# A change to a kernel

A Trainium2 kernel in Tile for eight cores. Each change is traced through the code before it is run; then its result is given, and at the end why.

## The inputs

From the reference program:

~~~python
kernel_name = 'mk_decoder_postln_d1_seqx_r8_ff77a2'
~~~

The reference program's inputs, by name, type and shape, before any split over the cores:

~~~text
x: bfloat16 [128, 64, 128]
ctx_1024: bfloat16 [128, 64, 128]
L0_attn_W_in: bfloat16 [384, 128]
L0_attn_W_out: bfloat16 [128, 128]
L0_attn_ln_g: bfloat16 [128]
L0_attn_ln_b: bfloat16 [128]
L0_xattn_ln1_g: bfloat16 [128]
L0_xattn_ln1_b: bfloat16 [128]
L0_xattn_ln2_g: bfloat16 [128]
L0_xattn_ln2_b: bfloat16 [128]
L0_xattn_Wq: bfloat16 [128, 1024]
L0_xattn_Wkv: bfloat16 [128, 2048]
L0_xattn_Wo: bfloat16 [1024, 128]
L0_ffn_W1: bfloat16 [8, 128, 512]
L0_ffn_b1: bfloat16 [8, 512]
L0_ffn_W2: bfloat16 [8, 512, 128]
L0_ffn_b2: bfloat16 [8, 128]
L0_ffn_Wg: bfloat16 [128, 8]
L0_ffn_bg: bfloat16 [8]
~~~

## The kernel

This version passes the check below. Lines that stand in the diff are not repeated here, as marked.

~~~python
import numpy as np
import ml_dtypes
from concourse import mybir
FP = mybir.dt.float32
BF = mybir.dt.bfloat16
AF = mybir.ActivationFunctionType
ALU = mybir.AluOpType
AX = mybir.AxisListType
# ... lines 9 to 14 stand in the diff
    return {"x": (ax, None, None), "ctx_1024": (ax, None, None)}
def kernel(tc, ins, outs):
    with tc.nc.allow_low_precision(reason="bf16 matmul operands"):
        _body(tc, ins, outs)
def _tables():
    inv = 1.0 / 10000.0 ** (np.arange(0, 64, 2, dtype=np.float32) / 64)
    fr = np.arange(64, dtype=np.float32)[:, None] * inv[None, :]
    fr = np.repeat(fr, 2, axis=-1)
    cs = np.concatenate([np.cos(fr), np.sin(fr)], axis=1)
# ... lines 24 to 30 stand in the diff
        s[j, j, :] = 1.0
    return s.reshape(16, 2048).astype(ml_dtypes.bfloat16)
def _body(tc, ins, outs):
    nc = tc.nc
    V, S, G, T = nc.vector, nc.scalar, nc.gpsimd, nc.tensor
    tab_d = nc.inline_tensor(_tables(), name="tab_const")
    sel_d = nc.inline_tensor(_sel(), name="sel_const")
    with (
        tc.sbuf_pool(name="const", bufs=1) as cp,
# ... lines 40 to 116 stand in the diff
                V.bn_aggr(mv[:, i, :], st[:])
# ... lines 118 to 202 stand in the diff
                pd = pb.tile([128, 4, 128], FP, name="b")
                for k in range(4):
                    c = 4 * half + k
                    T.matmul(pe[:, k, :], lhsT=qT[0:64, c, :], rhs=kT[0:64, c, :], start=True, stop=True)
# ... lines 207 to 292 stand in the diff
        def router(bi):
# ... lines 294 to 301 stand in the diff
            for w in range(nb):
                V.max(out=m8[:, w, :], in_=lg[:, w, :])
            df = wp.tile([128, 4], FP, name="df")
            V.tensor_tensor(df[:, 0:nb], m8[:, 0:nb, 0], m8[:, 0:nb, 1], op=ALU.subtract)
            th = wp.tile([128, 4], FP, name="th")
            S.activation(th[:, 0:nb], df[:, 0:nb], AF.Tanh, scale=0.5)
            g2 = wp.tile([128, 4], FP, name="g2")
            V.tensor_scalar(g2[:, 0:nb], th[:, 0:nb], scalar1=-0.5, scalar2=0.5, op0=ALU.mult, op1=ALU.add)
            eq = wp.tile([128, 4, 8], FP, name="eq")
            ge = wp.tile([128, 4, 8], FP, name="ge")
            def bc(ap):
                return ap.unsqueeze(2).to_broadcast([128, nb, 8])
            V.tensor_tensor(eq[:, 0:nb], lg[:, 0:nb], bc(m8[:, 0:nb, 0]), op=ALU.is_equal)
            V.tensor_tensor(ge[:, 0:nb], lg[:, 0:nb], bc(m8[:, 0:nb, 1]), op=ALU.is_ge)
            V.tensor_tensor(eq[:, 0:nb], eq[:, 0:nb], bc(th[:, 0:nb]), op=ALU.mult)
            V.tensor_tensor(eq[:, 0:nb], eq[:, 0:nb], bc(g2[:, 0:nb]), op=ALU.add)
            V.tensor_tensor(gates[:, t0:t0 + nb, :], eq[:, 0:nb], ge[:, 0:nb], op=ALU.mult)
            gb = wp.tile([128, 4, 8], BF, name="gb")
            V.tensor_copy(gb[:, 0:nb], gates[:, t0:t0 + nb, :])
            pgt = pm.tile([8, 4, 128], BF, name="m")
            for w in range(nb):
                T.transpose(pgt[:, w, :], gb[:, w, :], idn)
            gT = wp.tile([8, 4, 128], BF, name="gT")
            V.tensor_copy(gT[:, 0:nb], pgt[:, 0:nb])
# ... lines 326 to 351 stand in the diff
                        T.matmul(py[:, w, :], lhsT=hT[:, c, 0:n].rearrange("p (j w) -> p w j", w=nb)[:, w, :], rhs=w2[:, e, c, :], start=(c == 0), stop=(c == 3))
                for w in range(nb):
                    t = t0 + w
                    V.scalar_tensor_tensor(acc[:, t, :], in0=py[:, w, :], scalar=gates[:, t, e:e + 1], in1=acc[:, t, :], op0=ALU.mult, op1=ALU.add)
# ... lines 356 to 362 stand in the diff
            for i in range(nb):
                lnapply(V, X3[:, i, :], acc[:, t0 + i, :], mv[:, i, 0:1], rs[:, i:i + 1])
            every = cp.tile([128, 8, nb, 128], BF, name=f"every{bi}")
            with tc.collective(replica_groups=[list(range(8))], shared_outs=[every[:]], sems=1) as cc:
                (recv,) = cc.sems
                inc = cc.remote_dma_broadcast_einops(every[:], X3[:], remote_sem=recv, repeat="R p t f -> S p R t f")
# ... lines 369 to 394 stand in the diff
~~~

## The check

Each version is built for the chip and then run in the instruction-level simulator with its race detector on. The run must end, and the outputs must be finite and agree with the reference within bounds. A version can fail by a data race, a semaphore race, a deadlock, NaN or inf, wrong values, a read of memory that it has not written, or a refusal by the build. The simulator fills memory that was never written with NaN and refuses most reads of bytes that still belong to an earlier tile. Tile gives a tile its slot at its first write; tiles of one tag take their slots in the order in which the code first writes them, while other ready work may be reordered; a deadlock over slots is found when the kernel is built.

## Change 1, to the kernel above

~~~diff
--- before.py
+++ after.py
@@ -9,6 +9,7 @@
 NT = 8
 EPS = 1e-5
 TRUE_MAX = True
+V_ON_DVE = ()
 BLOCKS = [(0, 4), (4, 2), (6, 2)]
 def input_shard_spec():
     ax = ("core_a", "core_b", "hbm")
@@ -24,7 +25,10 @@
     cs = np.concatenate([cs, cs], axis=0)
     blk = np.kron(np.eye(2), np.ones((64, 64)))
     eye = np.eye(128)
-    return np.concatenate([eye, 2 * eye, blk, cs], axis=1).astype(ml_dtypes.bfloat16)
+    res = np.eye(128)
+    res[:, 127] = -1.0
+    res[127, :] = 0.0
+    return np.concatenate([eye, 2 * eye, blk, cs, res], axis=1).astype(ml_dtypes.bfloat16)
 def _sel():
     s = np.zeros((16, 16, 128), np.float32)
     for j in range(16):
@@ -40,77 +44,75 @@
         tc.sbuf_pool(name="w2", bufs=2) as wp,
         tc.sbuf_pool(name="w3", bufs=3) as wp3,
         tc.sbuf_pool(name="w6", bufs=6) as wp6,
-        tc.psum_pool(name="pb", bufs=4) as pb,
-        tc.psum_pool(name="pm", bufs=4) as pm,
+        tc.psum_pool(name="pb", bufs=5) as pb,
+        tc.psum_pool(name="pm", bufs=3) as pm,
     ):
         xv = ins["x"].rearrange("b s d -> (b s) d").rearrange("(t p) d -> p t d", p=128)
         cv = ins["ctx_1024"].rearrange("b s d -> (b s) d").rearrange("(t p) d -> p t d", p=128)
         X = cp.tile([128, NT, 128], BF, name="X")
         C = cp.tile([128, NT, 128], BF, name="C")
-        nc.sync.dma_start(out=X[:, 0:4, :], in_=xv[:, 0:4, :])
-        tab = cp.tile([128, 512], BF, name="tab")
+        nc.sync.dma_start(out=X[:, 0:2, :], in_=xv[:, 0:2, :])
+        tab = cp.tile([128, 640], BF, name="tab")
         nc.scalar.dma_start(out=tab[:], in_=tab_d[:, :])
         win = cp.tile([128, 3, 128], BF, name="win")
         nc.sync.dma_start(out=win[:], in_=ins["L0_attn_W_in"].rearrange("(c p) d -> p c d", p=128))
         vec = cp.tile([6, 128], BF, name="vec")
-        for i, n in enumerate(["L0_attn_ln_g", "L0_attn_ln_b", "L0_xattn_ln1_g", "L0_xattn_ln1_b", "L0_xattn_ln2_g", "L0_xattn_ln2_b"]):
+        for i, n in enumerate(["L0_attn_ln_g", "L0_attn_ln_b"]):
             nc.scalar.dma_start(out=vec[i:i + 1, :], in_=ins[n][:].unsqueeze(0))
-        nc.sync.dma_start(out=C[:, 0:4, :], in_=cv[:, 0:4, :])
-        wout = cp.tile([128, 128], BF, name="wout")
-        nc.sync.dma_start(out=wout[:], in_=ins["L0_attn_W_out"][:, :])
         wq = cp.tile([128, 1024], BF, name="wq")
         nc.sync.dma_start(out=wq[:], in_=ins["L0_xattn_Wq"][:, :])
         wkv = cp.tile([128, 2048], BF, name="wkv")
         nc.sync.dma_start(out=wkv[:], in_=ins["L0_xattn_Wkv"][:, :])
-        nc.sync.dma_start(out=X[:, 4:8, :], in_=xv[:, 4:8, :])
-        nc.sync.dma_start(out=C[:, 4:8, :], in_=cv[:, 4:8, :])
+        wout = cp.tile([128, 128], BF, name="wout")
+        nc.scalar.dma_start(out=wout[:], in_=ins["L0_attn_W_out"][:, :])
+        nc.sync.dma_start(out=C[:, 0:2, :], in_=cv[:, 0:2, :])
+        for i, n in enumerate(["L0_xattn_ln1_g", "L0_xattn_ln1_b", "L0_xattn_ln2_g", "L0_xattn_ln2_b"]):
+            nc.scalar.dma_start(out=vec[2 + i:3 + i, :], in_=ins[n][:].unsqueeze(0))
+        nc.sync.dma_start(out=X[:, 2:8, :], in_=xv[:, 2:8, :])
+        nc.sync.dma_start(out=C[:, 2:8, :], in_=cv[:, 2:8, :])
+        wo = cp.tile([128, 8, 128], BF, name="wo")
+        nc.sync.dma_start(out=wo[:], in_=ins["L0_xattn_Wo"].rearrange("(p c) d -> p c d", c=8))
         sel = cp.tile([16, 16, 128], BF, name="sel")
         nc.sync.dma_start(out=sel[:].rearrange("p a b -> p (a b)"), in_=sel_d[:, :])
-        wo = cp.tile([128, 8, 128], BF, name="wo")
-        nc.sync.dma_start(out=wo[:], in_=ins["L0_xattn_Wo"].rearrange("(p c) d -> p c d", c=8))
         wg = cp.tile([128, 8], BF, name="wg")
-        nc.sync.dma_start(out=wg[:], in_=ins["L0_ffn_Wg"][:, :])
-        bg = cp.tile([1, 8], BF, name="bg")
-        nc.sync.dma_start(out=bg[:], in_=ins["L0_ffn_bg"][:].unsqueeze(0))
+        nc.sync.dma_start(out=wg[0:127, :], in_=ins["L0_ffn_Wg"][0:127, :])
+        nc.sync.dma_start(out=wg[127:128, :], in_=ins["L0_ffn_bg"][:].unsqueeze(0))
+        wgl = cp.tile([127, 8], BF, name="wgl")
+        nc.sync.dma_start(out=wgl[:], in_=ins["L0_ffn_Wg"][127:128, :].to_broadcast([127, 8]))
         b2 = cp.tile([8, 128], BF, name="b2")
         nc.sync.dma_start(out=b2[:], in_=ins["L0_ffn_b2"][:, :])
-        b1r = cp.tile([8, 512], BF, name="b1r")
-        nc.sync.dma_start(out=b1r[:], in_=ins["L0_ffn_b1"][:, :])
         w1 = cp.tile([128, 8, 512], BF, name="w1")
-        nc.sync.dma_start(out=w1[:], in_=ins["L0_ffn_W1"].rearrange("e d f -> d e f"))
+        nc.sync.dma_start(out=w1[0:127], in_=ins["L0_ffn_W1"].rearrange("e d f -> d e f")[0:127])
+        nc.sync.dma_start(out=w1[127:128], in_=ins["L0_ffn_b1"][:, :].unsqueeze(0))
+        w1l = cp.tile([127, 8, 512], BF, name="w1l")
+        nc.sync.dma_start(out=w1l[:], in_=ins["L0_ffn_W1"].rearrange("e d f -> d e f")[127:128].to_broadcast([127, 8, 512]))
         w2 = cp.tile([128, 8, 4, 128], BF, name="w2")
         nc.sync.dma_start(out=w2[:], in_=ins["L0_ffn_W2"].rearrange("e (p c) d -> p e c d", c=4))
         idn, idn2, blk = tab[:, 0:128], tab[:, 128:256], tab[:, 256:384]
-        cos, sin = tab[:, 384:448], tab[:, 448:512]
+        cos, sin, res = tab[:, 384:448], tab[:, 448:512], tab[:, 512:640]
         nh = cp.tile([128, 16], FP, name="nh")
         V.memset(nh[:], -0.5)
-        one = cp.tile([1, 128], BF, name="one")
-        V.memset(one[:], 1.0)
-        NV = 4
+        ph = cp.tile([128, 4], FP, name="ph")
+        V.memset(ph[:], 0.5)
+        NV = 6
         Vt = cp.tile([128, NV, 16, 66], BF, name="Vt")
         V.memset(Vt[:, :, :, 64:66], 1.0)
+        X2T = cp.tile([128, NT * 128], BF, name="X2T")
+        G.memset(X2T[96:128, :], 1.0)
+        warm = cp.tile([128, 1], FP, name="warm")
+        S.activation(warm[:], nh[:, 0:1], AF.Exp)
         def rstd(out, var, n, eps=EPS):
             ve = wp6.tile([128, 16], FP, name="ve")
             V.tensor_scalar(ve[:, 0:n], var, scalar1=eps, scalar2=None, op0=ALU.add)
             G.tensor_tensor(out, ve[:, 0:n], nh[:, 0:n], op=ALU.pow)
-        pv = pm.tile([128, 8], BF, name="m")
-        T.transpose(pv[:, 0:6], vec[:], idn[0:6, 0:6])
         col = cp.tile([128, 6], FP, name="col")
-        V.tensor_copy(col[:], pv[:, 0:6])
-        pw = pm.tile([128, 512], BF, name="m")
-        for c in range(3):
-            T.transpose(pw[:, c * 128:(c + 1) * 128], win[:, c, :], idn)
         winT = cp.tile([128, 512], BF, name="winT")
-        V.tensor_copy(winT[:, 0:384], pw[:, 0:384])
-        wv4 = winT[:, 0:256].rearrange("p (q r) -> p q r", q=2)[:, :, 0:64].rearrange("p q (i two) -> p q i two", two=2)
-        rot4 = winT[:, 384:512].rearrange("p (q i two) -> p q i two", q=2, two=2)
-        V.tensor_scalar(rot4[:, :, :, 0], wv4[:, :, :, 1], scalar1=-1.0, scalar2=None, op0=ALU.mult)
-        V.tensor_copy(rot4[:, :, :, 1], wv4[:, :, :, 0])
         woutT = cp.tile([128, 128], BF, name="woutT")
         KVT = cp.tile([128, 16, 128], BF, name="KVT")
         X1 = cp.tile([128, NT, 128], BF, name="X1")
-        def stats4(src, n=4):
-            mv = wp3.tile([128, 4, 2], FP, name="mv")
+        Mt = cp.tile([128, 16, 128], BF, name="Mt")
+        def stats(src, n):
+            mv = wp6.tile([128, 4, 2], FP, name="mv")
             for i in range(n):
                 st = wp6.tile([128, 6], FP, name="st")
                 V.bn_stats(st[:], src(i))
@@ -118,85 +120,122 @@
             return mv
         def lnapply(eng, out, src, mean, rs):
             eng.tensor_scalar(out, src, scalar1=mean, scalar2=rs, op0=ALU.subtract, op1=ALU.mult)
-        def ctx_group(g):
-            mv = stats4(lambda i: C[:, 4 * g + i, :])
-            rs = wp3.tile([128, 4], FP, name="rsc")
-            rstd(rs[:], mv[:, :, 1], 4)
-            p = pm.tile([128, 4, 128], BF, name="m")
-            for i in range(4):
-                z = wp3.tile([128, 128], BF, name="zc")
-                lnapply(G, z[:], C[:, 4 * g + i, :], mv[:, i, 0:1], rs[:, i:i + 1])
-                T.transpose(p[:, i, :], z[:], idn)
-            S.activation(KVT[:, 8 * g:8 * g + 8, 0:64], p[:].rearrange("p t (b k) -> p (t b) k", b=2), AF.Identity, scale=col[:, 2:3], bias=col[:, 3:4])
-        def stage1(g):
-            mv = stats4(lambda i: X[:, 4 * g + i, :])
-            rs = wp3.tile([128, 4], FP, name="rsx")
-            rstd(rs[:], mv[:, :, 1], 4)
-            p = pm.tile([128, 4, 128], BF, name="m")
-            for i in range(4):
-                z = wp3.tile([128, 128], BF, name="zx")
-                lnapply(V, z[:], X[:, 4 * g + i, :], mv[:, i, 0:1], rs[:, i:i + 1])
-                T.transpose(p[:, i, :], z[:], idn)
-            xnT = wp.tile([128, 4, 128], BF, name="xnT")
+        def vec_cols(i0, n):
+            pv = pm.tile([128, 8], BF, name="m")
+            T.transpose(pv[:, 0:6], vec[:], idn[0:6, 0:6])
+            V.tensor_copy(col[:], pv[:, 0:6])
+        def win_prep():
+            pw = pm.tile([128, 512], BF, name="m")
+            for c in range(3):
+                T.transpose(pw[:, c * 128:(c + 1) * 128], win[:, c, :], idn)
+            V.tensor_copy(winT[:, 0:384], pw[:, 0:384])
+            wv4 = winT[:, 0:256].rearrange("p (q r) -> p q r", q=2)[:, :, 0:64].rearrange("p q (i two) -> p q i two", two=2)
+            rot4 = winT[:, 384:512].rearrange("p (q i two) -> p q i two", q=2, two=2)
+            V.tensor_scalar(rot4[:, :, :, 0], wv4[:, :, :, 1], scalar1=-1.0, scalar2=None, op0=ALU.mult)
+            V.tensor_copy(rot4[:, :, :, 1], wv4[:, :, :, 0])
+        def wout_prep():
+            pw2 = pm.tile([128, 128], BF, name="m")
+            T.transpose(pw2[:], wout[:], idn)
+            S.copy(woutT[:], pw2[:])
+        def stage1(g, first):
+            t0 = 2 * g
+            mv = stats(lambda i: X[:, t0 + i, :], 2)
+            rs = wp.tile([128, 2], FP, name="rsx")
+            rstd(rs[:], mv[:, 0:2, 1], 2)
+            mc = stats(lambda i: C[:, t0 + i, :], 2) if not first else None
+            yield
+            p = pm.tile([128, 2, 128], BF, name="m")
+            z = wp.tile([128, 2, 128], BF, name="zx")
+            for i in range(2):
+                lnapply(V if first else G, z[:, i, :], X[:, t0 + i, :], mv[:, i, 0:1], rs[:, i:i + 1])
+                T.transpose(p[:, i, :], z[:, i, :], idn)
+            if first:
+                vec_cols(0, 6)
+            xnT = wp.tile([128, 2, 128], BF, name="xnT")
             S.activation(xnT[:], p[:], AF.Identity, scale=col[:, 0:1], bias=col[:, 1:2])
-            qkv = wp.tile([128, 4, 512], BF, name="qkv")
-            ss = wp.tile([128, 4, 2], FP, name="ss")
-            for i in range(4):
+            if mc is None:
+                mc = stats(lambda i: C[:, t0 + i, :], 2)
+            yield
+            qkv = wp.tile([128, 2, 512], BF, name="qkv")
+            ss = wp.tile([128, 2, 2], FP, name="ss")
+            for i in range(2):
                 pq = pb.tile([128, 512], FP, name="b")
                 T.matmul(pq[:], lhsT=xnT[:, i, :], rhs=winT[:], start=True, stop=True)
                 S.copy(qkv[:, i, :], pq[:])
+            yield
+            for i in range(2):
                 for j in range(2):
-                    sq = wp3.tile([128, 128], BF, name="sq")
+                    sq = wp.tile([128, 128], BF, name="sq")
                     hv = qkv[:, i, j * 128:(j + 1) * 128]
                     V.tensor_tensor_reduce(out=sq[:], in0=hv, in1=hv, op0=ALU.mult, op1=ALU.add, scale=1.0, scalar=1e-6, accum_out=ss[:, i, j:j + 1])
-            rn = wp.tile([128, 4, 2], FP, name="rn")
-            G.tensor_tensor(rn[:].rearrange("p a b -> p (a b)"), ss[:].rearrange("p a b -> p (a b)"), nh[:, 0:8], op=ALU.pow)
+            rn = wp.tile([128, 2, 2], FP, name="rn")
             qk4 = qkv[:, :, 0:256].rearrange("p t (q r) -> p t q r", q=2)[:, :, :, 0:64]
-            t2 = wp.tile([128, 4, 2, 64], BF, name="t2")
+            t2 = wp.tile([128, 2, 2, 64], BF, name="t2")
             rt4 = qkv[:, :, 384:512].rearrange("p t (q r) -> p t q r", q=2)
-            for q in range(2):
-                V.tensor_tensor(t2[:, :, q, :], rt4[:, :, q, :], sin.unsqueeze(1).to_broadcast([128, 4, 64]), op=ALU.mult)
-                V.tensor_tensor(qk4[:, :, q, :], qk4[:, :, q, :], cos.unsqueeze(1).to_broadcast([128, 4, 64]), op=ALU.mult)
-                V.tensor_tensor(qk4[:, :, q, :], qk4[:, :, q, :], t2[:, :, q, :], op=ALU.add)
-            pa = pm.tile([128, 4, 128], FP, name="m")
-            py = pm.tile([128, 4, 128], BF, name="m")
-            for i in range(4):
-                kvp = wp3.tile([128, 128], BF, name="kvp")
+            if first:
+                G.tensor_tensor(rn[:].rearrange("p a b -> p (a b)"), ss[:].rearrange("p a b -> p (a b)"), nh[:, 0:4], op=ALU.pow)
+            E = V if first else G
+            for q in (1, 0):
+                E.tensor_tensor(t2[:, :, q, :], rt4[:, :, q, :], sin.unsqueeze(1).to_broadcast([128, 2, 64]), op=ALU.mult)
+                E.tensor_tensor(qk4[:, :, q, :], qk4[:, :, q, :], cos.unsqueeze(1).to_broadcast([128, 2, 64]), op=ALU.mult)
+                E.tensor_tensor(qk4[:, :, q, :], qk4[:, :, q, :], t2[:, :, q, :], op=ALU.add)
+            if not first:
+                G.tensor_tensor(rn[:].rearrange("p a b -> p (a b)"), ss[:].rearrange("p a b -> p (a b)"), nh[:, 0:4], op=ALU.pow)
+            yield
+            pa = pm.tile([128, 2, 128], FP, name="m")
+            for i in range(2):
+                kvp = wp.tile([128, 128], BF, name="kvp")
                 V.scalar_tensor_tensor(kvp[:], in0=qkv[:, i, 128:256], scalar=rn[:, i, 1:2], in1=qkv[:, i, 256:384], op0=ALU.mult, op1=ALU.mult)
                 T.matmul(pa[:, i, :], lhsT=blk, rhs=kvp[:], start=True, stop=True)
-            for i in range(4):
-                y = wp3.tile([128, 128], BF, name="y")
+            py = pm.tile([128, 2, 128], BF, name="m")
+            for i in range(2):
+                y = wp.tile([128, 128], BF, name="y")
                 V.scalar_tensor_tensor(y[:], in0=qkv[:, i, 0:128], scalar=rn[:, i, 0:1], in1=pa[:, i, :], op0=ALU.mult, op1=ALU.mult)
                 T.transpose(py[:, i, :], y[:], idn)
-            yT = wp.tile([128, 4, 128], BF, name="yT")
+            yT = wp.tile([128, 2, 128], BF, name="yT")
             S.copy(yT[:], py[:])
-            pu = pm.tile([128, 4, 128], FP, name="m")
-            for i in range(4):
+            yield
+            rc = wp.tile([128, 2], FP, name="rsc")
+            rstd(rc[:], mc[:, 0:2, 1], 2)
+            zc = wp.tile([128, 2, 128], BF, name="zc")
+            for i in range(2):
+                lnapply(G, zc[:, i, :], C[:, t0 + i, :], mc[:, i, 0:1], rc[:, i:i + 1])
+            pu = pm.tile([128, 2, 128], FP, name="m")
+            for i in range(2):
                 T.matmul(pu[:, i, :], lhsT=yT[:, i, :], rhs=woutT[:], start=True, stop=False)
-                T.matmul(pu[:, i, :], lhsT=idn2, rhs=X[:, 4 * g + i, :], start=False, stop=True)
-            mv2 = stats4(lambda i: pu[:, i, :])
-            ve2 = wp.tile([128, 2, 4], FP, name="ve2")
-            V.tensor_scalar(ve2[:, 0, :], mv2[:, :, 1], scalar1=EPS, scalar2=None, op0=ALU.add)
-            V.tensor_scalar(ve2[:, 1, :], mv2[:, :, 1], scalar1=1.0 + EPS, scalar2=EPS * EPS, op0=ALU.mult, op1=ALU.add)
-            rs2 = wp.tile([128, 2, 4], FP, name="rs2")
-            G.tensor_tensor(rs2[:].rearrange("p a b -> p (a b)"), ve2[:].rearrange("p a b -> p (a b)"), nh[:, 0:8], op=ALU.pow)
-            pl = pm.tile([128, 4, 128], BF, name="m")
-            for i in range(4):
-                zl = wp3.tile([128, 128], BF, name="zl")
+                T.matmul(pu[:, i, :], lhsT=idn2, rhs=X[:, t0 + i, :], start=False, stop=True)
+            mv2 = stats(lambda i: pu[:, i, :], 2)
+            ve2 = wp.tile([128, 2, 2], FP, name="ve2")
+            V.tensor_scalar(ve2[:, 0, :], mv2[:, 0:2, 1], scalar1=EPS, scalar2=None, op0=ALU.add)
+            V.tensor_scalar(ve2[:, 1, :], mv2[:, 0:2, 1], scalar1=1.0 + EPS, scalar2=EPS * EPS, op0=ALU.mult, op1=ALU.add)
+            rs2 = wp.tile([128, 2, 2], FP, name="rs2")
+            G.tensor_tensor(rs2[:].rearrange("p a b -> p (a b)"), ve2[:].rearrange("p a b -> p (a b)"), nh[:, 0:4], op=ALU.pow)
+            yield
+            pc = pm.tile([128, 2, 128], BF, name="m")
+            for i in range(2):
+                T.transpose(pc[:, i, :], zc[:, i, :], idn)
+            S.activation(KVT[:, 2 * t0:2 * t0 + 4, 0:64], pc[:].rearrange("p t (b k) -> p (t b) k", b=2), AF.Identity, scale=col[:, 2:3], bias=col[:, 3:4])
+            pl = pm.tile([128, 2, 128], BF, name="m")
+            for i in range(2):
+                zl = wp.tile([128, 128], BF, name="zl")
                 lnapply(V, zl[:], pu[:, i, :], mv2[:, i, 0:1], rs2[:, 1, i:i + 1])
                 T.transpose(pl[:, i, :], zl[:], idn)
-            S.activation(KVT[:, 8 * g:8 * g + 8, 64:128], pl[:].rearrange("p t (b k) -> p (t b) k", b=2), AF.Identity, scale=col[:, 4:5], bias=col[:, 5:6])
-            for i in range(4):
-                lnapply(V, X1[:, 4 * g + i, :], pu[:, i, :], mv2[:, i, 0:1], rs2[:, 0, i:i + 1])
-        Mt = cp.tile([128, 16, 128], BF, name="Mt")
+            S.activation(KVT[:, 2 * t0:2 * t0 + 4, 64:128], pl[:].rearrange("p t (b k) -> p (t b) k", b=2), AF.Identity, scale=col[:, 4:5], bias=col[:, 5:6])
+            yield
+            for i in range(2):
+                lnapply(V, X1[:, t0 + i, :], pu[:, i, :], mv2[:, i, 0:1], rs2[:, 0, i:i + 1])
+            yield
         def weights_m():
             qT = cp.tile([128, 8, 128], BF, name="qT")
             kT = cp.tile([128, 8, 128], BF, name="kT")
             for src, dst in ((wq, qT), (wkv, kT)):
-                p = pm.tile([128, 8, 128], BF, name="m")
-                for c in range(8):
-                    T.transpose(p[:, c, :], src[:, c * 128:(c + 1) * 128], idn)
-                V.tensor_copy(dst[:], p[:])
+                for half in range(2):
+                    p = pm.tile([128, 4, 128], BF, name="m")
+                    for c in range(4):
+                        cc = 4 * half + c
+                        T.transpose(p[:, c, :], src[:, cc * 128:(cc + 1) * 128], idn)
+                    S.copy(dst[:, 4 * half:4 * half + 4, :], p[:])
+                yield
             mv = Mt[:].rearrange("p (c two) d -> p c two d", two=2)
             for half in range(2):
                 pe = pb.tile([128, 4, 128], FP, name="b")
@@ -207,86 +246,96 @@
                     T.matmul(pd[:, k, :], lhsT=qT[64:128, c, :], rhs=kT[64:128, c, :], start=True, stop=True)
                 S.copy(mv[:, 4 * half:4 * half + 4, 0, :], pe[:])
                 S.copy(mv[:, 4 * half:4 * half + 4, 1, :], pd[:])
+                yield
         X2 = cp.tile([128, NT, 128], BF, name="X2")
-        X2T = cp.tile([128, NT * 128], BF, name="X2T")
         gates = cp.tile([128, NT, 8], FP, name="gates")
         acc = cp.tile([128, NT, 128], FP, name="acc")
-        OG = [(0, 6), (6, 5), (11, 5)]
-        state = {}
-        def xa_front(t):
-            QK = wp.tile([128, 2, 16, 64], BF, name="QK")
+        class Tile_:
+            pass
+        tiles = {}
+        def a_init(t):
+            st = Tile_()
+            st.QK = wp3.tile([128, 16, 2, 64], BF, name="QK")
+            if TRUE_MAX:
+                st.mx = wp3.tile([128, 16], FP, name="mx")
+            tiles[t] = st
+        def a_qk(t, i):
+            st = tiles[t]
             lT = KVT[:, 2 * t:2 * t + 2, 64:128]
-            for hh in range(4):
-                p = pb.tile([128, 4, 128], FP, name="b")
-                for h in range(4):
-                    T.matmul(p[:, h, :], lhsT=Mt[:, hh * 4 + h, :], rhs=lT, start=True, stop=True)
-                S.copy(QK[:, :, hh * 4:hh * 4 + 4, :].rearrange("p b h q -> p h b q"), p[:].rearrange("p h (b q) -> p h b q", b=2))
+            p = pb.tile([128, 4, 128], FP, name="b")
+            for h in range(4):
+                T.matmul(p[:, h, :], lhsT=Mt[:, i * 4 + h, :], rhs=lT, start=True, stop=True)
+            S.copy(st.QK[:, i * 4:i * 4 + 4].rearrange("p h b q -> p (h b q)"), p[:].rearrange("p h n -> p (h n)"))
+        def a_v(t, i):
+            b, n = i // 2, i % 2
+            vs = (2 * t + b) % NV
+            p = pb.tile([128, 512], FP, name="b")
+            T.matmul(p[:], lhsT=KVT[:, 2 * t + b, :], rhs=wkv[:, 1024 + n * 512:1024 + (n + 1) * 512], start=True, stop=True)
+            dst = Vt[:, vs, 8 * n:8 * n + 8, 0:64]
+            src = p[:].rearrange("p (h d) -> p h d", h=8)
+            if i in V_ON_DVE:
+                V.tensor_copy(dst, src)
+            else:
+                S.copy(dst, src)
+        def a_max(t, i):
+            st = tiles[t]
+            p = pb.tile([128, 4, 128], FP, name="b")
             for b in range(2):
-                vs = (2 * t + b) % NV
-                for n in range(2):
-                    pvv = pb.tile([128, 512], FP, name="b")
-                    T.matmul(pvv[:], lhsT=KVT[:, 2 * t + b, :], rhs=wkv[:, 1024 + n * 512:1024 + (n + 1) * 512], start=True, stop=True)
-                    dst = Vt[:, vs, 8 * n:8 * n + 8, 0:64]
-                    if b == 0 or n == 0:
-                        S.copy(dst, pvv[:].rearrange("p (h d) -> p h d", h=8))
-                    else:
-                        V.tensor_copy(dst, pvv[:].rearrange("p (h d) -> p h d", h=8))
-            if TRUE_MAX:
-                mx = wp.tile([128, 16], FP, name="mx")
+                for k in range(2):
+                    T.matmul(p[:, b * 2 + k, :], lhsT=st.QK[:, 4 * i + 2 * k:4 * i + 2 * k + 2, b, :], rhs=KVT[:, 2 * t + b, :], start=True, stop=True)
+            V.reduce_max(st.mx[:, 4 * i:4 * i + 4], p[:], axis=AX.X)
+        def a_maxT(t):
+            st = tiles[t]
+            nm = wp.tile([128, 16], BF, name="nm")
+            V.tensor_scalar(nm[:], st.mx[:], scalar1=-1.0, scalar2=None, op0=ALU.mult)
+            p = pm.tile([16, 128], BF, name="m")
+            T.transpose(p[:], nm[:], idn)
+            st.mT = wp3.tile([16, 128], BF, name="mT")
+            V.tensor_copy(st.mT[:], p[:])
+        def b_s(t, i):
+            st = tiles[t]
+            if i == 0:
+                st.PT = wp.tile([128, 4, 2, 4, 64], BF, name="PT")
+                st.On = wp.tile([128, 16, 64], BF, name="On")
+            p = pb.tile([128, 2, 4, 64], FP, name="b")
+            for b in range(2):
+                T.matmul(p[:, b], lhsT=KVT[:, 2 * t + b, :], rhs=st.QK[:, 4 * i:4 * i + 4, b, :], start=True, stop=not TRUE_MAX)
+                if TRUE_MAX:
+                    for k in range(2):
+                        T.matmul(p[:, b, 2 * k:2 * k + 2, :], lhsT=sel[:, i * 4 + b * 2 + k, :], rhs=st.mT[:], start=False, stop=(k == 1))
+            S.activation(st.PT[:, i].rearrange("p b h q -> p (b h q)"), p[:].rearrange("p b h q -> p (b h q)"), AF.Exp, scale=0.125)
+        def b_o(t, i):
+            st = tiles[t]
+            p = pm.tile([128, 4, 66], FP, name="m")
+            for h in range(4):
                 for b in range(2):
-                    for n in range(2):
-                        pmx = pb.tile([128, 4, 128], FP, name="b")
-                        for k in range(4):
-                            hp = 4 * n + k
-                            T.matmul(pmx[:, k, :], lhsT=QK[:, b, 2 * hp:2 * hp + 2, :], rhs=KVT[:, 2 * t + b, :], start=True, stop=True)
-                        V.reduce_max(mx[:, b * 8 + n * 4:b * 8 + n * 4 + 4], pmx[:], axis=AX.X)
-                nm = wp.tile([128, 16], BF, name="nm")
-                V.tensor_scalar(nm[:], mx[:], scalar1=-1.0, scalar2=None, op0=ALU.mult)
-                pmt = pm.tile([16, 128], BF, name="m")
-                T.transpose(pmt[:], nm[:], idn)
-                mT = wp.tile([16, 128], BF, name="mT")
-                V.tensor_copy(mT[:], pmt[:])
-            PT = []
-            for b in range(2):
-                qb = QK[:, b].rearrange("p h q -> p (h q)")
-                pt = wp6.tile([128, 16, 64], BF, name="pt")
-                for n in range(2):
-                    ps = pb.tile([128, 512], FP, name="b")
-                    T.matmul(ps[:], lhsT=KVT[:, 2 * t + b, :], rhs=qb[:, n * 512:(n + 1) * 512], start=True, stop=not TRUE_MAX)
-                    if TRUE_MAX:
-                        for k in range(4):
-                            T.matmul(ps[:, k * 128:(k + 1) * 128], lhsT=sel[:, b * 8 + n * 4 + k, :], rhs=mT[:], start=False, stop=(k == 3))
-                    S.activation(pt[:, 8 * n:8 * n + 8, :].rearrange("p h q -> p (h q)"), ps[:], AF.Exp, scale=0.125)
-                PT.append(pt)
-            state[t] = PT
-        def xa_back(t):
-            PT = state.pop(t)
-            On = wp.tile([128, 16, 64], BF, name="On")
-            for (h0, n) in OG:
-                p = pm.tile([128, 7, 66], FP, name="m")
-                for h in range(n):
-                    for b in range(2):
-                        T.matmul(p[64 * b:64 * b + 64, h, 0:65], lhsT=PT[b][:, h0 + h, :], rhs=Vt[:, (2 * t + b) % NV, h0 + h, 0:65], start=True, stop=True)
-                r = wp6.tile([128, 6], FP, name="r")
-                V.reciprocal(r[:, 0:n], p[:, 0:n, 64])
-                V.tensor_tensor(On[:, h0:h0 + n, :], p[:, 0:n, 0:64], r[:, 0:n].unsqueeze(2).to_broadcast([128, n, 64]), op=ALU.mult)
-            pt = pm.tile([128, 8, 128], BF, name="m")
-            Of = On[:].rearrange("p h d -> p (h d)").rearrange("p (j c) -> p c j", c=8)
-            for c in range(8):
-                T.transpose(pt[:, c, :], Of[:, c, :], idn)
-            OT = wp.tile([128, 8, 128], BF, name="OT")
-            V.tensor_copy(OT[:], pt[:])
-            pu = pm.tile([128, 128], FP, name="m")
-            for c in range(8):
-                T.matmul(pu[:], lhsT=OT[:, c, :], rhs=wo[:, c, :], start=(c == 0), stop=False)
-            T.matmul(pu[:], lhsT=idn, rhs=X1[:, t, :], start=False, stop=True)
-            mv = stats4(lambda i: pu[:], 1)
-            rs = wp3.tile([128, 1], FP, name="rso")
-            rstd(rs[:], mv[:, 0, 1:2], 1)
-            lnapply(V, X2[:, t, :], pu[:], mv[:, 0, 0:1], rs[:])
-            p2 = pm.tile([128, 128], BF, name="m")
-            T.transpose(p2[:], X2[:, t, :], idn)
-            V.tensor_copy(X2T[:, t * 128:(t + 1) * 128], p2[:])
+                    T.matmul(p[64 * b:64 * b + 64, h, 0:65], lhsT=st.PT[:, i, b, h, :], rhs=Vt[:, (2 * t + b) % NV, 4 * i + h, 0:65], start=True, stop=True)
+            r = wp.tile([128, 4], FP, name="r")
+            V.reciprocal(r[:], p[:, :, 64])
+            V.tensor_tensor(st.On[:, 4 * i:4 * i + 4, :], p[:, :, 0:64], r[:].unsqueeze(2).to_broadcast([128, 4, 64]), op=ALU.mult)
+        def c_piece(t, i):
+            st = tiles[t]
+            if i == 0:
+                pt = pm.tile([128, 8, 128], BF, name="m")
+                Of = st.On[:].rearrange("p h d -> p (h d)").rearrange("p (j c) -> p c j", c=8)
+                for c in range(8):
+                    T.transpose(pt[:, c, :], Of[:, c, :], idn)
+                st.OT = wp.tile([128, 8, 128], BF, name="OT")
+                V.tensor_copy(st.OT[:], pt[:])
+            elif i == 1:
+                st.pu = pm.tile([128, 128], FP, name="m")
+                for c in range(8):
+                    T.matmul(st.pu[:], lhsT=st.OT[:, c, :], rhs=wo[:, c, :], start=(c == 0), stop=False)
+                T.matmul(st.pu[:], lhsT=idn, rhs=X1[:, t, :], start=False, stop=True)
+                st.mv = stats(lambda _: st.pu[:], 1)
+                st.rs = wp.tile([128, 1], FP, name="rso")
+                rstd(st.rs[:], st.mv[:, 0, 1:2], 1)
+            elif i == 2:
+                lnapply(V, X2[:, t, :], st.pu[:], st.mv[:, 0, 0:1], st.rs[:])
+            else:
+                p2 = pm.tile([128, 128], BF, name="m")
+                T.transpose(p2[:], X2[:, t, :], idn)
+                V.tensor_copy(X2T[0:127, t * 128:(t + 1) * 128], p2[0:127, :])
         def toks(blkno, w):
             t0, nb = BLOCKS[blkno]
             return X2T[:, t0 * 128:(t0 + nb) * 128].rearrange("p (j w) -> p w j", w=nb)[:, w, :]
@@ -294,8 +343,7 @@
             t0, nb = BLOCKS[bi]
             pg = pm.tile([128, 4, 8], FP, name="m")
             for w in range(nb):
-                T.matmul(pg[:, w, :], lhsT=toks(bi, w), rhs=wg[:], start=True, stop=False)
-                T.matmul(pg[:, w, :], lhsT=one[:], rhs=bg[:], start=False, stop=True)
+                T.matmul(pg[:, w, :], lhsT=toks(bi, w), rhs=wg[:], start=True, stop=True)
             lg = wp.tile([128, 4, 8], FP, name="lg")
             V.tensor_copy(lg[:, 0:nb, :], pg[:, 0:nb, :])
             m8 = wp.tile([128, 4, 8], FP, name="m8")
@@ -326,26 +374,19 @@
             pz = pm.tile([128, 4, 128], FP, name="m")
             for w in range(nb):
                 T.matmul(pz[:, w, :], lhsT=gT[:, w, :], rhs=b2[:], start=True, stop=False)
-                T.matmul(pz[:, w, :], lhsT=toks(bi, w), rhs=idn, start=False, stop=True)
+                T.matmul(pz[:, w, :], lhsT=toks(bi, w), rhs=res, start=False, stop=True)
             V.tensor_copy(acc[:, t0:t0 + nb, :], pz[:, 0:nb])
-        b1c = cp.tile([128, 4, 8], FP, name="b1c")
-        def bias1():
-            p = pm.tile([128, 4, 8], BF, name="m")
-            b1v = b1r[:].rearrange("e (p c) -> e c p", c=4)
-            for c in range(4):
-                T.transpose(p[:, c, :], b1v[:, c, :], idn[0:8, 0:8])
-            V.tensor_copy(b1c[:], p[:])
         def ffn(bi):
             t0, nb = BLOCKS[bi]
             n = nb * 128
             rhs = X2T[:, t0 * 128:t0 * 128 + n]
             for e in range(8):
-                hT = wp3.tile([128, 4, 512], BF, name="hT")
+                hT = wp.tile([128, 4, 512], BF, name="hT")
                 w1e = w1[:, e, :].rearrange("p (j c) -> p c j", c=4)
                 for c in range(4):
                     p = pb.tile([128, 512], FP, name="b")
                     T.matmul(p[:, 0:n], lhsT=w1e[:, c, :], rhs=rhs, start=True, stop=True)
-                    S.activation(hT[:, c, 0:n], p[:, 0:n], AF.Gelu, bias=b1c[:, c, e:e + 1])
+                    S.activation(hT[:, c, 0:n], p[:, 0:n], AF.Gelu)
                 py = pm.tile([128, 4, 128], FP, name="m")
                 for w in range(nb):
                     for c in range(4):
@@ -356,7 +397,7 @@
         of = outs[0].rearrange("(r b) s d -> r (b s) d", r=8)
         def finish(bi):
             t0, nb = BLOCKS[bi]
-            mv = stats4(lambda i: acc[:, t0 + i, :], nb)
+            mv = stats(lambda i: acc[:, t0 + i, :], nb)
             rs = wp3.tile([128, 4], FP, name="rsf")
             rstd(rs[:, 0:nb], mv[:, 0:nb, 1], nb)
             X3 = cp.tile([128, nb, 128], BF, name=f"X3{bi}")
@@ -369,26 +410,61 @@
                 cc.wait_inc(recv, inc, acquire=[every[:]])
             dst = of[:, t0 * 128:(t0 + nb) * 128, :].rearrange("r (p w) d -> p r (w d)", w=nb)
             nc.sync.dma_start(out=dst, in_=every[:].rearrange("p r w d -> p r (w d)"))
-        pw2 = pm.tile([128, 128], BF, name="m")
-        stage1_pre = True
-        T.transpose(pw2[:], wout[:], idn)
-        V.tensor_copy(woutT[:], pw2[:])
-        stage1(0)
-        ctx_group(0)
-        weights_m()
-        xa_front(0)
-        stage1(1)
-        ctx_group(1)
-        for t in range(NT):
-            if t + 1 < NT:
-                xa_front(t + 1)
-            xa_back(t)
-            if t == 2:
-                bias1()
-            if t == 3:
-                router(0)
-        router(1)
-        router(2)
+        def w1_prep(e):
+            if e == 0:
+                V.tensor_tensor(wg[0:127, :], wg[0:127, :], wgl[:], op=ALU.subtract)
+            G.tensor_tensor(w1[0:127, e, :], w1[0:127, e, :], w1l[:, e, :], op=ALU.subtract)
+        ET = mybir.EngineType
+        LB = 2 if TRUE_MAX else 1
+        with tc.manual_schedule(engines={ET.PE, ET.Activation, ET.DVE, ET.Pool}):
+            g0 = stage1(0, True)
+            wm = weights_m()
+            next(g0)
+            win_prep()
+            next(g0)
+            next(wm)
+            next(g0)
+            next(wm)
+            next(g0)
+            wout_prep()
+            next(g0)
+            next(wm)
+            next(g0)
+            next(wm)
+            next(g0)
+            gen = None
+            for s in range(NT + LB + 2):
+                tb, tcx = s - LB, s - LB - 1
+                if s % 2 == 0 and s // 2 + 1 < 4:
+                    gen = stage1(s // 2 + 1, False)
+                if s < NT:
+                    a_init(s)
+                for i in range(4):
+                    ob = (tb, i - 1) if i else (tb - 1, 3)
+                    if 0 <= ob[0] < NT:
+                        b_o(*ob)
+                    if s < NT:
+                        a_qk(s, i)
+                    if 0 <= tb < NT:
+                        b_s(tb, i)
+                    if TRUE_MAX:
+                        om = (s, i - 1) if i else (s - 1, 3)
+                        if 0 <= om[0] < NT:
+                            a_max(*om)
+                            if om[1] == 3:
+                                a_maxT(om[0])
+                    if s < NT:
+                        a_v(s, i)
+                    if 0 <= tcx < NT:
+                        c_piece(tcx, i)
+                    if s == 0 and i == 0:
+                        next(g0)
+                    if gen is not None:
+                        next(gen, None)
+                    if s == 3 or s == 4:
+                        w1_prep((s - 3) * 4 + i)
+        for bi in range(3):
+            router(bi)
         for bi in range(3):
             ffn(bi)
             finish(bi)
~~~

### Trace

1. Diff in order.
   - `V_ON_DVE = ()`.
   - `_tables` gains `res`, so `tab` is 640 wide.
   - PSUM goes to `pb` 5 and `pm` 3.
   - DMAs are reordered and split. `wg` and `w1` get row 127 from `bg` and `b1`; `wgl`/`w1l` are new, and `one`, `bg`, `b1r`, `b1c` go.
   - `NV` becomes 6. `X2T` rows 96:128 are set to 1.0. `ph` and `warm` are new.
   - `stage1` becomes a generator on two tiles with the context part merged in. `weights_m` yields.
   - `xa_front`/`xa_back` split into `a_*`, `b_*`, `c_piece`, with `QK` laid out `[h, b, q]`.
   - The router and FFN lose their bias operands.
   - A `manual_schedule` block replaces the driver.

2. Banks. `pb` 5 + `pm` 3 = 8 banks. The largest tiles are `[128, 512]` FP and `[128, 8, 128]` BF, 2048 bytes each. PSUM is exactly full.

3. Does the bias row preserve the algebra? `X2` is a layer norm without gain, so its features sum to zero and x127 = -(x0+...+x126). Row 127 of `X2T` is 1. The logits become the sum over k<127 of x_k(wg_k - wg_127), plus bg, which is what `w1_prep` builds for `wg`. The same holds for `w1` and `b1`; hidden index f = 4j+c, as in the old `b1v`. `res` is the identity on columns 0..126, column 127 is -1, and row 127 is zeroed last, so the ones row adds nothing. The algebra holds.

4. Who writes row 127? `G.memset(X2T[96:128, :], 1.0)` comes first; later `V.tensor_copy(X2T[0:127, ...], p2[0:127, :])` stops at row 126. Rows 96..126 are written twice, in dependency order. Every column block t=0..7 is copied before `router(0)`. `w1_prep` gets e=0..3 at s=3 and 4..7 at s=4, so every expert is done once. Nothing is left unwritten.

5. Rounding. `wg`/`w1` differences are rounded to bf16, and the -sum carries the rounding of 127 bf16 values, roughly 0.013 rms. That is close to the size of the existing bf16 noise, but a near-tied second expert could flip. The bounds are not printed; this remains a small risk.

6. Generator counts. `g0` has 8 yields: 7 `next(g0)` precede the loop and the eighth runs at s=0, i=0; the final `yield` avoids StopIteration. `wm` has 4 yields and 4 calls. For later groups, the generator made at even s runs segments 1-4 at s and 5-8 at s+1. Group 1 (tiles 2,3) starts at s=0, finishes KVT at s=1, i=2 and X1 at s=1, i=3. `a_qk(2,0)` comes at s=2. Group 3 (tiles 6,7) finishes at s=5, before s=6. In time.

7. `col` and `winT`. `win_prep` writes all 512 columns before segment 3. `vec_cols` runs in segment 2 before the first activation that uses `col`, and all six `vec` rows have DMAs. Closed.

8. Pipeline, LB=2. At s=0, i=0: `a_qk(0,0)`, `a_v(0,0)`. At i=1 `a_max(0,0)` reads heads 0..3, which are written. At s=1, i=0: `a_max(0,3)`, then `a_maxT(0)`. At s=2: `b_s(0,i)` reads `mT`. `b_o(0,3)` and `c_piece(0,0)` come at s=3, i=0, in that order. Last: s=9 has `b_s(7,*)`, s=10 has `b_o(7,3)` and `c_piece(7,0..3)`, and s=11 is empty. All eight tiles are completed.

9. Does `Vt` lose live data with six slots? Tile 3 uses slots 0,1, the same as tile 0. `a_v(3,0)` is at s=3, i=0. The last reader of tile 0 is `b_o(0,3)`, with `ob = (tb - 1, 3)` = (0,3), the first call of that iteration. The read precedes the write in program order, and Tile inserts the wait. The 64:66 ones are never overwritten.

10. Max indexing. `a_max` puts (b,k) at `p[:, b*2+k]`, reduced into mx column 4i+2b+k, with partitions (2 heads, 64 q). `b_s` adds `sel[:, i*4 + b*2 + k, :]` times `mT` to `p[:, b, 2k:2k+2, :]`, the same heads and batch. QK order `h b q` matches `lT` columns (b q). PT order `b h q` matches `p`, and `b_o` reads `PT[:, i, b, h, :]`. Consistent.

11. Accumulation. In `b_s` each b opens with start=True, then adds k=0,1 before the next b opens. The Trainium skill's PSUM page says a first matmul clears the bits of the whole bank but not its data; by then b=0 is finished. In `pu[:, i, :]` each pair closes before the next opens. In `b_o` every matmul is a group of its own. No partial sum is lost.

12. Can the three `pm` slots deadlock in written order? Worst is s+1 odd. At i=1 `st.pu` is taken by `c_piece`, then the generator's `pu`. At i=2 `b_o` takes the third and drains it on V. `c_piece(.,2)` is the last read of `st.pu`. Segment 7 then takes `pc` and `pl` beside `pu`: three again. At i=3 `b_o` and `p2` are transient, and segment 8 ends `pu`. In the prologue `pu` lives with `pc` and `pl`. Never four, and each freeing read comes before the next taking write in the order. `pb` tiles are all drained in the call that fills them. No cycle.

13. Other tags. QK (3): tile 3 is first written at s=3, and tile 0 is last read at s=2, i=3. PT (2): tile t+2 starts at s=t+4; tile t ends at s=t+3. `On` and `OT` are similar. `mT` (3) spans s=t+1..t+2. `mv` (6) holds at most `mc`, `mv`, `mv2` and one from `c_piece`. `qkv`, `ss`, `rn` (2) have one generator at a time. These fit.

14. Operand legality. Pool touches only SBUF: `zx`, `zc`, rotation, `pow`, `w1`, the `X2T` memset and the broadcasts in `finish`. The skill forbids Pool PSUM. V instructions with a PSUM input have one: `y` takes `pa` beside `qkv`, and the On multiply takes `p` beside `r`. In-place rotation on Pool follows the `sq` reads on V, a tracked WAR. `nh[:, 0:4]` matches the flattened 2×2. DMAs of 127 partitions give 127·8 = 1016 runs, far below the skill's 65,535 limit.

15. Weighing. No certain fault appears. The riskiest new access is `a_v` overwriting `Vt` slots; it is closed by `b_o(*ob)` being placed first in the iteration. Next is the three-slot `pm` budget, closed by `c_piece(.,2)` before segment 7. Residual doubt lies in rounding and unseen builder rules. The forecast is a pass.

Verdict before the run: it passes the check (chance of passing: 80 in 100).

### Result

The version was refused by the build.

~~~text
AssertionError: matmul: the stationary operand (lhsT) lowers to [[2048, 128], [128, 2], [1, 64]], which must be a [K, M] pattern with exactly one free dimension (got 3 dims including the partition dim); slice or rearrange lhsT so its free dims merge (the compiler back end: "RHS AP can only have one free dimension")
~~~

## Trying a fix

The message names a stationary operand with pattern [[2048, 128], [128, 2], [1, 64]]. The row of 2048 elements is the new `QK`, `[128, 16, 2, 64]`, and only `a_max` passes it as `lhsT`: `st.QK[:, 4 * i + 2 * k:4 * i + 2 * k + 2, b, :]`. With batch inside head, two heads of one batch lie 2 * 64 = 128 elements apart while each run has 64, so the dims cannot merge. The old layout had batch outside head, step 64, and merged. Step 10 checked the order of this layout but not the form of `lhsT`. One repair is to make the two heads of one batch adjacent. Laying `QK` out as group, batch, head, query (4, 2, 4, 64) gives that, and the four heads that `b_s` reads become contiguous too. The declaration, the copy in `a_qk` and both readers must change together. The other printed `lhsT` slices of the change have one free dimension.

~~~diff
--- before.py
+++ after.py
@@ -256,5 +256,5 @@
         def a_init(t):
             st = Tile_()
-            st.QK = wp3.tile([128, 16, 2, 64], BF, name="QK")
+            st.QK = wp3.tile([128, 4, 2, 4, 64], BF, name="QK")
             if TRUE_MAX:
                 st.mx = wp3.tile([128, 16], FP, name="mx")
@@ -266,5 +266,5 @@
             for h in range(4):
                 T.matmul(p[:, h, :], lhsT=Mt[:, i * 4 + h, :], rhs=lT, start=True, stop=True)
-            S.copy(st.QK[:, i * 4:i * 4 + 4].rearrange("p h b q -> p (h b q)"), p[:].rearrange("p h n -> p (h n)"))
+            S.copy(st.QK[:, i].rearrange("p b h q -> p h b q"), p[:].rearrange("p h (b q) -> p h b q", b=2))
         def a_v(t, i):
             b, n = i // 2, i % 2
@@ -283,5 +283,5 @@
             for b in range(2):
                 for k in range(2):
-                    T.matmul(p[:, b * 2 + k, :], lhsT=st.QK[:, 4 * i + 2 * k:4 * i + 2 * k + 2, b, :], rhs=KVT[:, 2 * t + b, :], start=True, stop=True)
+                    T.matmul(p[:, b * 2 + k, :], lhsT=st.QK[:, i, b, 2 * k:2 * k + 2, :], rhs=KVT[:, 2 * t + b, :], start=True, stop=True)
             V.reduce_max(st.mx[:, 4 * i:4 * i + 4], p[:], axis=AX.X)
         def a_maxT(t):
@@ -300,5 +300,5 @@
             p = pb.tile([128, 2, 4, 64], FP, name="b")
             for b in range(2):
-                T.matmul(p[:, b], lhsT=KVT[:, 2 * t + b, :], rhs=st.QK[:, 4 * i:4 * i + 4, b, :], start=True, stop=not TRUE_MAX)
+                T.matmul(p[:, b], lhsT=KVT[:, 2 * t + b, :], rhs=st.QK[:, i, b, :, :], start=True, stop=not TRUE_MAX)
                 if TRUE_MAX:
                     for k in range(2):
~~~

The stationary slice becomes two adjacent runs of 64, one free dimension of 128, as in the kernel before the change. Head, batch and query still match `sel`, `mT` and `PT`, and the tile keeps 2048 elements per partition. The permuted copy has the form of the old one. Calls after the first `a_max` were never built, so the `b_s` output with two free dims, the three `pm` slots and the rounding of the weight differences remain the risks. A pass is likely. Chance of passing: 76 in 100.

The patched version passed the check.

The run confirms that the regrouped `QK` meets the build's rule and that the outputs agree with the reference; the patched version was not run on a chip. The patch cures the fault for the check and gives up only the flat copy in `a_qk`. The forecast's "`b_s` output with two free dims" is written so, but `p[:, b]` is 4 adjacent runs of 64, one of 256. No hunk was tested alone.

## Why change 1 failed

The deciding rule is that `lhsT`, outside `perf_mode=DoubleRow`, must lower to a partition dimension and exactly one free dimension; two written dims are allowed where they merge, as where the outer step equals the inner run. It comes from the build's own message. Before the change, `xa_front` met it with the slice `QK[:, b, 2 * hp:2 * hp + 2, :]`, whose two heads were adjacent because batch lay outside head.

On a chip. The build refuses this version, so no program exists and nothing reaches a chip.

The trace in hindsight. Step 10 read the very operand and closed it with "QK order `h b q` matches `lT` columns (b q)". That settles which values meet, and its matching holds, but it says nothing of the access pattern that the operand lowers to. Step 14, on operand legality, covered Pool, PSUM inputs and DMA runs, and never opened a matmul's `lhsT`. The diff prints both layouts, so comparing the head step with the run length in each would have shown one free dim in the removed code and two in the new.

Step 12 also slips at segment 7, in the loop and in the prologue: the `KVT` activation reads `pc` for the last time before `pl` is written, so at most two of the three slots are needed there. Its conclusion stands. Step 5 puts the rounding at roughly 0.013 rms; the passing run shows that the bounds are met, not that figure.

To carry over. When a change alters the layout or the slice of a tile that feeds a matmul as `lhsT`, write out the step and count of each sliced dim and check that the free dims merge into one.
